# A change to a kernel

A Trainium2 kernel in raw Bass. Each change is traced through the code before it is run; then its result is given, and at the end why.

## The inputs

The reference program's inputs, by name, type and shape:

~~~text
L0_attn_x: float32 [32, 256, 128]
L0_attn_W_in: float32 [512, 128]
L0_attn_conv_w: float32 [256, 1, 4]
L0_attn_conv_b: float32 [256]
L0_attn_W_x: float32 [288, 256]
L0_attn_W_dt: float32 [256, 256]
L0_attn_b_dt: float32 [256]
L0_attn_A_log: float32 [256, 16]
L0_attn_D: float32 [256]
L0_attn_W_out: float32 [128, 256]
L0_ffn_w_gate: float32 [128, 8]
L0_ffn_w1: float32 [8, 128, 256]
L0_ffn_w3: float32 [8, 128, 256]
L0_ffn_w2: float32 [8, 256, 128]
~~~

## The kernel

This version passes the check below. Parts that the changes do not touch are left out, as marked.

~~~python
import concourse.bass as bass
from concourse import mybir
from contextlib import ExitStack
F32 = mybir.dt.float32
F32R = mybir.dt.float32r
I32 = mybir.dt.int32
U32 = mybir.dt.uint32
ALU = mybir.AluOpType
ACT = mybir.ActivationFunctionType
AX_X = mybir.AxisListType.X
P = 128
BATCH, SEQ, D = 32, 256, 128
TOKENS = BATCH * SEQ
TILES = TOKENS // P
GROUP = 512
GROUPS = TOKENS // GROUP
GT = GROUP // P
SPG = GROUP // SEQ
INNER, STATE, TAPS = 256, 16, 4
HALVES = INNER // P
EXPERTS, HID, TOP_K = 8, 256, 2
SLOTS = 512
PAIRS = TOKENS * TOP_K
MOE_TILES = (PAIRS + EXPERTS * (SLOTS - 1)) // SLOTS
EPS = 1e-5
QUARTERS = 4
FILLED = 16 * 2 * GT
QT = TILES // QUARTERS
OWN, SHARE, HOME = D, D + 2, D + 4
ROW = D + 5
STEPS_A = 11
EXP_CAP = 40.0
SLOT3 = 3
REGION = TOKENS + SLOTS
CHUNKS = ((0, 1), (1, 1), (2, 2))
SETUP_AT = (5, 7, 9)
BLOCK = 2 * GT
BLOCKS = TILES // BLOCK
SUMS = (6, 7, 0, 1, 2, 3, 4, 5)
EARLY = (6, 7)
STORES = (0, 1, 2, 3, 4, 5, 6, 7)
OUTS = 4
CHAIN = 7
def block_kernel(nc, x, W_in, conv_w, conv_b, W_x, W_dt, b_dt, A_log, D_skip, W_out,
                 w_gate, w1, w3, w2, out):
    xs_dram = nc.dram_tensor("moe_in", (EXPERTS * REGION, ROW), F32, kind="Internal").ap()
    yt_dram = nc.dram_tensor("moe_out", (PAIRS, D), F32, kind="Internal").ap()
    ctx = ExitStack()
    with ctx:
        def sb(name, shape, dt=F32):
            return ctx.enter_context(nc.sbuf_tensor(name, shape, dt))
        def pb(name):
            return ctx.enter_context(nc.psum_tensor(name, [P, 2 * GROUP], F32))
        def sem(name):
            return ctx.enter_context(nc.semaphore(name))
        xacc = sb("xacc", [P, TILES, D])
        xnT = sb("xnT", [P, TOKENS])
        xn = sb("xn", [P, TILES * ROW])
        xn_row = xn[:, :].rearrange("p (t r) -> p t r", r=ROW)
        WinT = sb("WinT", [P, 2 * INNER])
        Wc = sb("Wc", [P, HALVES, INNER])
        WgB = sb("WgB", [P, 4, P])
        WoT = sb("WoT", [P, HALVES, D])
        cw = sb("cw", [P, HALVES, TAPS])
        cb = sb("cb", [P, HALVES])
# ... lines 66 to 69 left out
        ident = sb("ident", [P, P])
        slot_u = sb("slot_u", [P, TOP_K, TILES], U32)
        eid_i = sb("eid_i", [P, MOE_TILES], I32)
        src_i = sb("src_i", [P, MOE_TILES], I32)
# ... lines 74 to 76 left out
        bdt05 = sb("bdt05", [P, HALVES])
        chosen = sb("chosen", [P, TOP_K, TILES, EXPERTS])
        sf = sb("sf", [P, TOP_K, TILES])
        zrow = sb("zrow", [P, 1, ROW])
        tile_r = sb("tile_r", [P, MOE_TILES])
        mine = sb("mine", [P, GT, TOP_K])
        part = sb("part", [P, GT, TOP_K])
        slot_p = sb("slot_p", [P, 2, GT])
        acc = sb("acc", [P, HALVES, GROUP])
        xc = sb("xc", [P, SLOT3, HALVES, GROUP])
        sz = sb("sz", [P, SLOT3, HALVES, GROUP])
# ... lines 88 to 92 left out
        ybuf = sb("ybuf", [P, HALVES, GROUP])
        y2 = sb("y2", [P, HALVES, GROUP])
# ... lines 95 to 98 left out
        xlo = sb("xlo", [P, 2, SLOTS], F32R)
        def in_xn(at, n):
            return xn[:, at:at + n]
        w13 = [in_xn(512 * b, 512) for b in range(2)]
# ... lines 103 to 107 left out
        def flat(t):
            return t.rearrange("p a b -> p (a b)")
# ... lines 110 to 137 left out
        def je(t):
            return t.rearrange("p (j e) -> p j e", e=EXPERTS)
        L = je(hbuf[:, 0, :])
# ... lines 141 to 155 left out
        PA, PB, PC, PD = pb("PA"), pb("PB"), pb("PC"), pb("PD")
# ... lines 157 to 172 left out
        s_lcp = sem("s_lcp")
# ... lines 174 to 177 left out
        s_slot = sem("s_slot")
# ... lines 179 to 186 left out
        s_xc = sem("s_xc")
        s_sz = sem("s_sz")
        s_u = sem("s_u")
        s_g = sem("s_g")
# ... lines 191 to 193 left out
        s_dt = sem("s_dt")
        s_th = sem("s_th")
        s_al = sem("s_al")
        s_thg = sem("s_thg")
        s_ch = sem("s_ch")
        s_y2 = sem("s_y2")
        s_out = sem("s_out")
        s_add = sem("s_add")
# ... lines 202 to 220 left out
        s_got = [sem(f"s_got_{k}") for k in range(BLOCKS)]
        s_store = sem("s_store")
        x_q = x.rearrange("b l d -> (b l) d").rearrange("(q j p) d -> q p j d", q=QUARTERS, p=P)
        out_t = out.rearrange("b l d -> (b l) d").rearrange("(j p) d -> p j d", p=P)
        yt_b = yt_dram.rearrange("(b k p j) d -> p b k j d", k=TOP_K, p=P, j=BLOCK)
        ctx.enter_context(nc.allow_non_contiguous_dma(reason="three vectors of 256 elements"))
        block = ctx.enter_context(nc.Block())
        def mixer(eng, step, first, last):
            def whole(g):
                step(g, g % SLOT3, g + 1 < GROUPS, 0 <= g < GROUPS, 1 <= g <= GROUPS, g >= 2)
            start = max(first, 2)
            for g in range(first, min(start, last)):
                whole(g)
            turns = max(min(last, GROUPS - 1) - start, 0) // SLOT3
            if turns:
                with eng.Fori(0, turns) as i:
                    for k in range(SLOT3):
                        step(i * SLOT3 + (start + k), (start + k) % SLOT3, True, True, True, True)
            for g in range(start + turns * SLOT3, last):
                whole(g)
        @block.sync
        def _(sp):
            for q in range(QUARTERS):
                if q == 0:
                    sp.dma_start(xacc[:, 0:QT // 2, :], x_q[q][:, 0:QT // 2]).then_inc(s_x0, 16)
                    sp.dma_start(xacc[:, QT // 2:QT, :], x_q[q][:, QT // 2:QT]).then_inc(s_x[q], 16)
                else:
                    sp.dma_start(xacc[:, q * QT:(q + 1) * QT, :], x_q[q]).then_inc(s_x[q], 16)
                if q == 0:
                    sp.dma_start(wg[:, :], w_gate).then_inc(s_wg, 16)
# ... lines 251 to 260 left out
            def entry(table, t, last):
                at = slice(t, t + 1) if isinstance(t, int) else bass.ds(t, 1)
                return sp.value_load(table[0:1, at], min_val=0, max_val=last)
# ... lines 264 to 278 left out
            def load_down(t, b, first):
                e = entry(eid_i, t, EXPERTS - 1)
                if not first:
                    sp.wait_ge(s_y, t - 1)
                sp.dma_start(w2b[b].rearrange("p (o k d) -> p o k d", o=1, k=HALVES),
                             w2[bass.ds(e, 1)].rearrange("e (k p) d -> p e k d", p=P)).then_inc(s_w2[b], 16)
# ... lines 285 to 289 left out
                             zrow[:, :, :].broadcast_to([P, GT, ROW])).then_inc(s_fill, 16)
            sp.wait_ge(s_fill, 16 * EXPERTS)
            sp.wait_ge(s_scat, 16 * TOP_K * TILES)
            load_up(0, 0, True)
            load_down(0, 0, True)
            load_up(1, 1, True)
            load_down(1, 1, True)
            load_up(2, 0, False)
            load_up(3, 1, False)
            with sp.Fori(0, (MOE_TILES - 5) // 2) as i:
                load_down(i * 2 + 2, 0, False)
                load_up(i * 2 + 4, 0, False)
                load_down(i * 2 + 3, 1, False)
                load_up(i * 2 + 5, 1, False)
            t = MOE_TILES - 3
            load_down(t, 0, False)
            load_up(t + 2, 0, False)
            load_down(t + 1, 1, False)
            load_down(t + 2, 0, False)
            for k in STORES:
                sp.wait_ge(s_got[k], 16 * TOP_K)
                sp.wait_ge(s_add, 2 * k + 3)
                at = slice(k * BLOCK, (k + 1) * BLOCK)
                sp.dma_start(out_t[:, at], xacc[:, at]).then_inc(s_store, 16)
            sp.wait_ge(s_store, 16 * BLOCKS)
        @block.gpsimd
        def _(gp):
            gp.memset(ident[:, :], 0.0).then_inc(s_cst, 1)
            gp.memset(tri, 0.0).then_inc(s_cst, 1)
            gp.memset(ones_pp, 1.0).then_inc(s_cst, 1)
            gp.memset(inv16, 1.0 / STATE).then_inc(s_cst, 1)
            gp.memset(ones64, 1.0).then_inc(s_cst, 1)
            gp.iota(iot[:, 0:128], [[0, EXPERTS], [SLOTS, 16]], base=0, channel_multiplier=0).then_inc(s_cst, 1)
            gp.iota(iot[:, 128:128 + EXPERTS], [[-1, EXPERTS]], base=EXPERTS, channel_multiplier=0).then_inc(s_cst, 1)
            gp.iota(iot[:, 256:256 + MOE_TILES], [[1, MOE_TILES]], base=0, channel_multiplier=0).then_inc(s_cst, 1)
            gp.iota(iot[:, 320:320 + EXPERTS], [[REGION, EXPERTS]], base=0, channel_multiplier=0).then_inc(s_cst, 1)
            gp.iota(iot[:, 136:136 + TILES], [[TOP_K * P * BLOCK, BLOCKS], [1, BLOCK]], base=0, channel_multiplier=BLOCK).then_inc(s_cst, 1)
            gp.iota(iot[:, 200:201], [[0, 1]], base=PAIRS, channel_multiplier=1).then_inc(s_cst, 1)
            gp.wait_ge(s_cst, 11)
            gp.affine_select(out=ident[:, :], in_=ident[:, :], compare_op=ALU.not_equal, fill=1.0,
                             base=0, pattern=[[-1, P]], channel_multiplier=1).then_inc(s_cst, 1)
            gp.affine_select(out=tri, in_=tri, compare_op=ALU.is_ge, fill=1.0,
                             base=0, pattern=[[-1, P]], channel_multiplier=1).then_inc(s_cst, 1)
            for n, (q0, qn) in enumerate(CHUNKS):
                gp.wait_ge(s_slot, n + 1)
                for j in range(q0 * QT, (q0 + qn) * QT):
                    for k in range(TOP_K):
                        gp.indirect_dma_start(xs_dram, bass.IndirectOffsetOnAxis(ap=slot_u[:, k, j:j + 1], axis=0),
                                              xn_row[:, j, :], None).then_inc(s_scat, 16)
            for t in range(MOE_TILES):
                gp.wait_ge(s_dst, t + 1)
                gp.wait_ge(s_yc, t + 1)
                for j in range(GT):
                    gp.indirect_dma_start(yt_dram, bass.IndirectOffsetOnAxis(ap=dst_u[:, t, j:j + 1], axis=0),
                                          yo[t % OUTS][:, j, :], None, bounds_check=PAIRS - 1, oob_is_err=False).then_inc(s_ys[t % OUTS], 16)
            for b in range(OUTS):
                gp.wait_ge(s_ys[b], 16 * GT * len(range(b, MOE_TILES, OUTS)))
            for pair in range(0, BLOCKS, 2):
                for c in range(TOP_K):
                    for k in SUMS[pair:pair + 2]:
                        if c:
                            gp.wait_ge(s_got[k], 16)
                        elif k not in EARLY:
                            gp.wait_ge(s_add, 2 * k + 3)
                        gp.dma_start(xacc[:, k * BLOCK:(k + 1) * BLOCK, :], yt_b[:, k, c],
                                     accum_op=ALU.add).then_inc(s_got[k], 16)
        @block.tensor
        def _(pe):
            def setup(r):
                if r == 0:
                    pe.wait_ge(s_wld, 16 * 10)
                    for a in range(4):
                        pe.transpose(PB[:, a * P:(a + 1) * P], win_raw[:, a, :], ident[:, :])
                    for kb in range(2):
                        for ob in range(2):
                            at = 512 + kb * 256 + ob * 128
                            last = pe.transpose(PB[:, at:at + P], wdt_raw[:, ob, kb * P:(kb + 1) * P], ident[:, :])
                elif r == 1:
                    pe.wait_ge(s_wcp, 2)
                    for ib in range(2):
                        pe.transpose(PB[:, ib * P:(ib + 1) * P], wo_raw[:, ib * P:(ib + 1) * P], ident[:, :])
                    for n, rows in enumerate((wxB, wxC)):
                        for ib in range(2):
                            at = 512 + (n * 2 + ib) * P
                            last = pe.matmul(PB[:, at:at + P], rows[:, ib * P:(ib + 1) * P], inv16, start=True, stop=True)
                else:
                    pe.wait_ge(s_wcp, 4)
                    for ib in range(2):
                        for kb in range(2):
                            last = pe.matmul(PB[:, ib * 256:(ib + 1) * 256], wx_raw[:, kb, ib * P:(ib + 1) * P],
                                             wdtT[:, kb, :], start=(kb == 0), stop=(kb == 1))
                last.then_inc(s_wtp, 1)
            pe.wait_ge(s_cst, 13)
            pe.wait_ge(s_wg, 16)
            def logits(g):
                pe.wait_ge(s_xnT, g + 1)
                q = g * GT // QT
                if q >= 2:
                    pe.wait_ge(s_lcp, q - 1)
                for j in range(GT * g, GT * g + GT):
                    at = (q + 1) % 2 * 512 + j * EXPERTS
                    last = pe.matmul(PC[:, at:at + EXPERTS], xnT[:, j * P:(j + 1) * P],
                                     wg[:, :], start=True, stop=True)
                last.then_inc(s_lg, 1)
            def ranks(n):
                q0, qn = CHUNKS[n]
                pe.wait_ge(s_msk, n + 1)
                m = msk[:, q0 * QT:(q0 + qn) * QT, :].rearrange("p j e -> p (j e)")
                at, to = q0 * QT * EXPERTS, (q0 + qn) * QT * EXPERTS
                pe.matmul(PD[:, at:to], tri, m, start=True, stop=True).then_inc(s_rk, 1)
                pe.matmul(PD[:, 512 + at:512 + to], ones_pp, m, start=True, stop=True).then_inc(s_rk, 1)
            def mix(g, slot, a, b, c, d):
                static = isinstance(g, int)
                if a:
                    src = xnT[:, bass.ds(g * GROUP + GROUP, GROUP)] if not static else \
                        xnT[:, (g + 1) * GROUP:(g + 2) * GROUP]
                    if not (static and g + 1 < 1):
                        pe.wait_ge(s_taps, g + 1)
                    for c_ in range(HALVES):
                        last = pe.matmul(PA[:, c_ * GROUP:(c_ + 1) * GROUP], WinT[:, c_ * P:(c_ + 1) * P], src,
                                         start=True, stop=True)
                    last.then_inc(s_xp, 1)
                if d:
                    pe.wait_ge(s_y2, g - 1)
                    if b:
                        pe.wait_ge(s_sz, g + 1)
                    else:
                        pe.wait_ge(s_add, g - 1)
                    for j in range(GT):
                        for k in range(HALVES):
                            last = pe.matmul(PB[:, j * D:(j + 1) * D], y2[:, k, j * P:(j + 1) * P], WoT[:, k, :],
                                             start=(k == 0), stop=(k == 1))
                    last.then_inc(s_out, 1)
                if b:
                    pe.wait_ge(s_xc, g + 1)
                    if not (static and g < 1):
                        pe.wait_ge(s_dt, g)
                    else:
                        pe.wait_ge(s_lcp, QUARTERS)
                    for c_ in range(HALVES):
                        for k in range(HALVES):
                            last = pe.matmul(PC[:, c_ * GROUP:(c_ + 1) * GROUP], Wc[:, k, c_ * P:(c_ + 1) * P],
                                             xc[:, slot, k, :], start=(k == 0), stop=(k == 1))
                    last.then_inc(s_u, 1)
                if a:
                    if not (static and g + 1 < 1):
                        pe.wait_ge(s_sz, g + 1)
                    if d:
                        pe.wait_ge(s_add, g)
                    for c_ in range(HALVES):
                        last = pe.matmul(PB[:, c_ * GROUP:(c_ + 1) * GROUP],
                                         WinT[:, INNER + c_ * P:INNER + (c_ + 1) * P], src, start=True, stop=True)
                    last.then_inc(s_z, 1)
                if b:
                    if not (static and g < 1):
                        pe.wait_ge(s_thg, g)
                    else:
                        pe.wait_ge(s_slot, len(CHUNKS))
                    for n in range(2):
                        for k in range(HALVES):
                            last = pe.matmul(PD[:, n * GROUP:(n + 1) * GROUP], WgB[:, n * 2 + k, :],
                                             xc[:, slot, k, :], start=(k == 0), stop=(k == 1))
                    last.then_inc(s_g, 1)
            for g in range(GROUPS):
                pe.wait_ge(s_xn, g + 1)
                if g >= 2:
                    pe.wait_ge(s_xnT, g - 1)
                for j in range(GT):
                    t = g * GT + j
                    at = (g % 2) * 512 + j * P
                    last = pe.transpose(PA[:, at:at + P], xn_row[:, t, 0:D], ident[:, :])
                last.then_inc(s_xt, 1)
                if g * GT % QT:
                    logits(g - 1)
                if (g + 1) * GT % QT == 0:
                    logits(g)
                if g in SETUP_AT:
                    setup(SETUP_AT.index(g))
                for n, (q0, qn) in enumerate(CHUNKS):
                    if g == (q0 + qn) * QT // GT - 1:
                        if n == len(CHUNKS) - 1:
                            pe.wait_ge(s_xnT, GROUPS)
                            pe.wait_ge(s_wcp, 8)
                            mixer(pe, mix, -1, 0)
                        ranks(n)
            pe.sem_inc(s_out, 1)
            mixer(pe, mix, 0, STEPS_A)
            def transp(t, n, b, first):
                pe.wait_ge(s_xs[b], n * 16 + 16)
                if not first:
                    pe.wait_ge(s_xhi, t)
                    pe.wait_ge(s_xlo, t)
                for j in range(GT):
                    last = pe.transpose(PD[:, j * P:(j + 1) * P], xs[b][:, j, 0:D], ident[:, :])
                last.then_inc(s_T, 1)
            def up(t, b, first):
                pe.wait_ge(s_wlo, t + 1)
                pe.wait_ge(s_xhi, t + 1)
                for m, (ps, free, done) in enumerate(((PA, s_sil, s_h1), (PB, s_hid, s_h3))):
                    if not first:
                        pe.wait_ge(free, t)
                    out_c = [ps[:, c_ * SLOTS:(c_ + 1) * SLOTS] for c_ in range(HALVES)]
                    w_c = [slice(m * HID + c_ * P, m * HID + (c_ + 1) * P) for c_ in range(HALVES)]
                    for o, at in zip(out_c, w_c):
                        pe.matmul(o, whi[:, b, at], xhi[:, b, :], start=True, stop=False)
                        pe.matmul(o, wlo[:, b, at], xhi[:, b, :], start=False, stop=False)
                    pe.wait_ge(s_xlo, t + 1)
                    for o, at in zip(out_c, w_c):
                        last = pe.matmul(o, whi[:, b, at], xlo[:, b, :], start=False, stop=True)
                    last.then_inc(done, 1)
            def down(t, n, b, first):
                pe.wait_ge(s_hid, t + 1)
                pe.wait_ge(s_w2[b], n * 16 + 16)
                if not first:
                    pe.wait_ge(s_yc, t)
                for j in range(GT):
                    for k in range(HALVES):
                        last = pe.matmul(PD[:, 512 + j * D:512 + (j + 1) * D],
                                         hid[b][:, k * SLOTS + j * P:k * SLOTS + (j + 1) * P],
                                         w2b[b][:, k * D:(k + 1) * D], start=(k == 0), stop=(k == 1))
                last.then_inc(s_y, 1)
            pe.wait_ge(s_thg, STEPS_A)
            pe.wait_ge(s_taps, STEPS_A + 1)
            pe.wait_ge(s_sz, STEPS_A + 1)
            pe.wait_ge(s_add, STEPS_A - 1)
            transp(0, 0, 0, True)
            up(0, 0, True)
            transp(1, 0, 1, False)
            up(1, 1, False)
            transp(2, 1, 0, False)
            down(0, 0, 0, True)
            with pe.Fori(0, (MOE_TILES - 3) // 2) as i:
                up(i * 2 + 2, 0, False)
                transp(i * 2 + 3, i + 1, 1, False)
                down(i * 2 + 1, i, 1, False)
                up(i * 2 + 3, 1, False)
                transp(i * 2 + 4, i + 2, 0, False)
                down(i * 2 + 2, i + 1, 0, False)
            t = MOE_TILES - 1
            up(t, 0, False)
            down(t - 1, (t - 1) // 2, 1, False)
            down(t, t // 2, 0, False)
            pe.wait_ge(s_sil, MOE_TILES)
            pe.wait_ge(s_hid, MOE_TILES)
            pe.wait_ge(s_yc, MOE_TILES)
            mixer(pe, mix, STEPS_A, GROUPS + 2)
        @block.scalar
        def _(act):
            act.preload_act_table_set("sqrt_and_others")
            def setup(r):
                act.wait_ge(s_wtp, r + 1)
                if r == 0:
                    act.activation(WinT[:, :], PB[:, 0:512], ACT.Copy).then_inc(s_wcp, 1)
                    act.activation(wdtT, PB[:, 512:1024].rearrange("p (a b) -> p a b", a=2), ACT.Copy).then_inc(s_wcp, 1)
                elif r == 1:
                    act.activation(WoT[:, :, :], PB[:, 0:256].rearrange("p (a b) -> p a b", a=2), ACT.Copy,
                                   scale=-0.125).then_inc(s_wcp, 1)
                    act.activation(WgB[:, :, :], PB[:, 512:1024].rearrange("p (a b) -> p a b", a=4),
                                   ACT.Copy).then_inc(s_wcp, 1)
                else:
                    act.activation(Wc[:, :, :], PB[:, 0:512].rearrange("p (a b) -> p a b", a=2),
                                   ACT.Copy).then_inc(s_wcp, 1)
                    act.activation(dsk8[:, :], dsk[:, :], ACT.Copy, scale=-8.0).then_inc(s_wcp, 1)
                    act.activation(nbdt[:, :], bdt[:, :], ACT.Copy, scale=-1.0).then_inc(s_wcp, 1)
                    act.activation(bdt05[:, :], bdt[:, :], ACT.Copy, scale=0.05).then_inc(s_wcp, 1)
            def softmax_exp(n):
                q0, qn = CHUNKS[n]
                J = slice(q0 * QT, (q0 + qn) * QT)
                act.preload_act_table_set("natural_log_exp_and_others")
                act.wait_ge(s_dlt, n + 1)
                act.activation(den[:, J], dlt[:, J], ACT.Exp).then_inc(s_edl, 1)
            for q in range(QUARTERS):
                act.wait_ge(s_var, q + 1)
                act.activation(std, var, ACT.Sqrt).then_inc(s_std, 1)
                if 0 < q < QUARTERS - 1:
                    softmax_exp(q - 1)
                    act.preload_act_table_set("sqrt_and_others")
                for g in range(q * GROUPS // QUARTERS, (q + 1) * GROUPS // QUARTERS):
                    act.wait_ge(s_xt, g + 1)
                    act.activation(xnT[:, g * GROUP:(g + 1) * GROUP], PA[:, (g % 2) * 512:(g % 2) * 512 + 512],
                                   ACT.Copy).then_inc(s_xnT, 1)
                    if g - 1 in SETUP_AT:
                        setup(SETUP_AT.index(g - 1))
            def mix(g, slot, a, b, c, d):
                static = isinstance(g, int)
                nxt = (slot + 1) % SLOT3
                if not (b or c):
                    act.preload_act_table_set("silu_and_others")
                if a:
                    act.wait_ge(s_xp, g + 2)
                    if not (static and g + 1 < 1):
                        act.wait_ge(s_xc, g + 1)
                    for c_ in range(HALVES):
                        last = act.activation(acc[:, c_, :], PA[:, c_ * GROUP:(c_ + 1) * GROUP], ACT.Identity,
                                              bias=cb[:, c_:c_ + 1], scale=cw[:, c_, TAPS - 1:TAPS])
                    last.then_inc(s_tap0, 1)
                if c:
                    act.wait_ge(s_dt, g)
                    if not (static and g < 2):
                        act.wait_ge(s_ch, g * CHAIN - 2 * CHAIN + 1)
                    for c_ in range(HALVES):
                        last = act.activation(th[:, c_, :], ebuf[:, c_, :], ACT.Tanh, scale=0.05,
                                              bias=bdt05[:, c_:c_ + 1])
                    last.then_inc(s_th, 1)
                    act.wait_ge(s_th, g)
                    if not (static and g < 2):
                        act.wait_ge(s_ch, g * CHAIN - 2 * CHAIN + 5)
                    act.activation(al[:, :, :], th[:, :, :], ACT.Copy, bias=0.5, scale=0.5).then_inc(s_al, 1)
                if b:
                    act.preload_act_table_set("natural_log_exp_and_others")
                    act.wait_ge(s_u, g + 1)
                    if not (static and g < 1):
                        act.wait_ge(s_th, g)
                    for c_ in range(HALVES):
                        last = act.activation(ebuf[:, c_, :], PC[:, c_ * GROUP:(c_ + 1) * GROUP], ACT.Abs,
                                              bias=bdt[:, c_:c_ + 1])
                    last.then_inc(s_abs, 1)
                    act.wait_ge(s_abs, g + 1)
                    act.activation(ebuf[:, :, :], ebuf[:, :, :], ACT.Exp, scale=-1.0).then_inc(s_exp, 1)
                    act.wait_ge(s_exp, g + 1)
                    act.activation(ebuf[:, :, :], ebuf[:, :, :], ACT.Ln, bias=1.0).then_inc(s_ln, 1)
                    act.preload_act_table_set("silu_and_others")
                if a:
                    act.wait_ge(s_z, g + 2)
                    act.activation(sz[:, nxt].rearrange("p a b -> p (a b)"), PB[:, :], ACT.Silu).then_inc(s_sz, 1)
                if b:
                    act.wait_ge(s_g, g + 1)
                    act.activation(thg[:, slot].rearrange("p a b -> p (a b)"), PD[:, :], ACT.Tanh,
                                   scale=0.5).then_inc(s_thg, 1)
                if a:
                    act.wait_ge(s_taps, g + 2)
                    act.activation(xc[:, nxt], acc[:, :, :], ACT.Silu).then_inc(s_xc, 1)
            mixer(act, mix, -1, 0)
            softmax_exp(2)
# ... lines 624 to 626 left out
            def round_w(t, n, b, first):
                act.wait_ge(s_w13[b], n * 32 + 32)
                if not first:
                    act.wait_ge(s_h3, t - 1)
                act.activation(whi[:, b, :], w13[b], ACT.Copy).then_inc(s_whi, 1)
            def round_x(t, b):
                act.wait_ge(s_T, t + 1)
                act.activation(xhi[:, b, :], PD[:, 0:512], ACT.Copy).then_inc(s_xhi, 1)
            def gate(t, first):
                act.wait_ge(s_h1, t + 1)
                if not first:
                    act.wait_ge(s_hid, t)
                act.activation(sil, PA[:, :], ACT.Silu).then_inc(s_sil, 1)
            def tile_step(t, n, b, more):
                if more:
                    round_w(t + 1, n + b, 1 - b, False)
                gate(t, False)
                if more:
                    round_x(t + 1, 1 - b)
# ... lines 646 to 664 left out
        def _(ve):
            count = [0]
            def link(ins):
                count[0] += 1
                ins.then_inc(s_dve, 1)
                ve.wait_ge(s_dve, count[0])
            ve.sem_inc(s_add, 1)
            def statistics(q):
                ve.wait_ge(s_x[q] if q else s_x0, 16)
                for j in range(QT):
                    if q == 0 and j == QT // 2:
# ... lines 676 to 680 left out
                link(last)
                ve.tensor_scalar(var, mv[:, :, 1], EPS, None, ALU.add).then_inc(s_var, 1)
                ve.wait_ge(s_var, q + 1)
                ve.wait_ge(s_std, q + 1)
# ... lines 685 to 689 left out
            def scale(q, first=0, last_g=QT // GT):
                for j in range(first * GT, last_g * GT):
                    t = q * QT + j
                    last = ve.tensor_scalar(xn_row[:, t, 0:D], xacc[:, t, :], mv[:, j, 0:1], rst[:, j:j + 1],
                                            ALU.subtract, ALU.mult)
                    if j % GT == GT - 1:
                        last.then_inc(s_xn, 1)
                ve.wait_ge(s_xn, q * QT // GT + last_g)
            def norm(q):
                statistics(q)
                scale(q)
            def pick(logit, best, oh, t_, c_, shape):
                rev_b = rev.unsqueeze(1).broadcast_to(shape)
                link(ve.reduce_max(best, logit, AX_X))
                link(ve.tensor_tensor(t_, logit, best.unsqueeze(2).broadcast_to(shape), ALU.is_equal))
                link(ve.tensor_tensor(t_, t_, rev_b, ALU.mult))
                link(ve.reduce_max(c_, t_, AX_X))
                link(ve.tensor_tensor(oh, rev_b, c_.unsqueeze(2).broadcast_to(shape), ALU.is_equal))
            def take_logits(q):
                ve.wait_ge(s_lg, (q + 1) * QT // GT)
                at, Q = (q + 1) % 2 * 512, slice(q * QT, (q + 1) * QT)
                ve.tensor_copy(L[:, Q, :], je(PC[:, at:at + 512])[:, Q, :]).then_inc(s_lcp, 1)
            def chunk(n):
                q0, qn = CHUNKS[n]
                return q0 * QT, qn * QT, slice(q0 * QT, (q0 + qn) * QT)
            def choose(n):
                j0, jn, J = chunk(n)
                shape = [P, jn, EXPERTS]
                ve.wait_ge(s_lcp, (j0 + jn) // QT)
                pick(L[:, J, :], m1[:, J], oh1[:, J, :], tmp[:, J, :], xn_row[:, J, OWN], shape)
                link(ve.scalar_tensor_tensor(L2[:, J, :], oh1[:, J, :], -3.0e38, L[:, J, :], ALU.mult, ALU.add))
                pick(L2[:, J, :], m2[:, J], oh2[:, J, :], tmp[:, J, :], xn_row[:, J, OWN + 1], shape)
                ve.tensor_tensor(msk[:, J, :], oh1[:, J, :], oh2[:, J, :], ALU.add).then_inc(s_msk, 1)
                ve.tensor_tensor(dlt[:, J], m2[:, J], m1[:, J], ALU.subtract).then_inc(s_dlt, 1)
            def place(n):
# ... lines 725 to 738 left out
                ve.wait_ge(s_edl, n + 1)
                link(ve.tensor_scalar(c1[:, J], den[:, J], 1.0, None, ALU.add))
                link(ve.reciprocal(xn_row[:, J, SHARE], c1[:, J]))
                link(ve.tensor_tensor(xn_row[:, J, SHARE + 1], xn_row[:, J, SHARE], den[:, J], ALU.mult))
                ve.tensor_copy(slot_u[:, :, J], sf[:, :, J]).then_inc(s_slot, 1)
            def chain(g, slot, part):
                prv = (slot + 2) % SLOT3
                gates = thg[:, prv]
                def step(ins):
                    ins.then_inc(s_ch, 1)
                def after(n):
                    ve.wait_ge(s_ch, g * CHAIN - CHAIN + n)
                if part == 0:
                    ve.wait_ge(s_th, g)
                    step(ve.scalar_tensor_tensor(gbuf[:, :, :], th[:, :, :], -1.0, xc[:, prv], ALU.add, ALU.mult))
                    ve.wait_ge(s_al, g)
                    step(ve.tensor_scalar(al[:, :, :], al[:, :, :], 0.01, 0.99, ALU.max, ALU.min))
                elif part == 1:
                    after(2)
                    step(ve.memset(al[:, :, :].rearrange("p a (s l) -> p a s l", s=SPG)[:, :, :, 0], 0.0))
                    ve.wait_ge(s_thg, g)
                    step(ve.scalar_tensor_tensor(gbuf[:, :, :], gates[:, 0:1, :].broadcast_to([P, HALVES, GROUP]), 1.0,
                                                 gbuf[:, :, :], ALU.add, ALU.mult))
                elif part == 2:
                    after(4)
                    step(ve.tensor_tensor_scan(hbuf[:, :, :].rearrange("p a b -> p (a b)"),
                                               al[:, :, :].rearrange("p a b -> p (a b)"),
                                               gbuf[:, :, :].rearrange("p a b -> p (a b)"), 0.0, ALU.mult, ALU.add))
                elif part == 3:
                    after(5)
                    step(ve.scalar_tensor_tensor(ybuf[:, :, :], gates[:, 1:2, :].broadcast_to([P, HALVES, GROUP]), 1.0,
                                                 hbuf[:, :, :], ALU.add, ALU.mult))
                else:
                    after(6)
                    for c_ in range(HALVES):
                        last = ve.scalar_tensor_tensor(ybuf[:, c_, :], xc[:, prv, c_, :], dsk8[:, c_:c_ + 1],
                                                       ybuf[:, c_, :], ALU.mult, ALU.add)
                    step(last)
                    after(7)
                    ve.wait_ge(s_out, g)
                    ve.tensor_tensor(y2[:, :, :], ybuf[:, :, :], sz[:, prv], ALU.mult).then_inc(s_y2, 1)
            def softplus(g):
                ve.wait_ge(s_ln, g + 1)
                for c_ in range(HALVES):
                    last = ve.scalar_tensor_tensor(ebuf[:, c_, :], PC[:, c_ * GROUP:(c_ + 1) * GROUP],
                                                   nbdt[:, c_:c_ + 1], ebuf[:, c_, :], ALU.max, ALU.add)
                last.then_inc(s_dt, 1)
            def tap(g, j, c_):
                if c_ == 0:
                    if j == 1:
                        ve.wait_ge(s_tap0, g + 2)
                    else:
                        ve.wait_ge(s_cv, g * 2 + j + 1)
                a_v = acc[:, c_, :].rearrange("p (s l) -> p s l", s=SPG)[:, :, j:SEQ]
                p_v = PA[:, c_ * GROUP:(c_ + 1) * GROUP].rearrange("p (s l) -> p s l", s=SPG)
                ins = ve.scalar_tensor_tensor(a_v, p_v[:, :, 0:SEQ - j], cw[:, c_, TAPS - 1 - j:TAPS - j],
                                              a_v, ALU.mult, ALU.add)
                if c_ == HALVES - 1:
                    ins.then_inc(s_taps if j == TAPS - 1 else s_cv, 1)
            def add_out(g):
                static = isinstance(g, int)
                ve.wait_ge(s_out, g)
                if static and (g - 2) // 2 in EARLY:
                    ve.wait_ge(s_got[(g - 2) // 2], 16 * TOP_K)
                at = bass.ds(g * GT - 2 * GT, GT) if not static else slice((g - 2) * GT, (g - 1) * GT)
                ve.tensor_tensor(xacc[:, at, :], PB[:, 0:GROUP].rearrange("p (j d) -> p j d", j=GT),
                                 xacc[:, at, :], ALU.add).then_inc(s_add, 1)
            def mix(g, slot, a, b, c, d):
                if a:
                    tap(g, 1, 0)
                    tap(g, 1, 1)
                if d:
                    add_out(g)
                if c:
                    chain(g, slot, 0)
                if a:
                    tap(g, 2, 0)
                if c:
                    chain(g, slot, 1)
                if a:
                    tap(g, 2, 1)
                if c:
                    chain(g, slot, 2)
                if a:
                    tap(g, 3, 0)
                if c:
                    chain(g, slot, 3)
                if a:
                    tap(g, 3, 1)
                if c:
                    chain(g, slot, 4)
                if b:
                    softplus(g)
            def mix_before_experts(g, slot, a, b, c, d):
                tap(g, 1, 0)
                tap(g, 1, 1)
                add_out(g)
                chain(g, slot, 0)
                for j in (2, 3):
                    tap(g, j, 0)
                    tap(g, j, 1)
                softplus(g)
# ... lines 841 to 887 left out
            ve.tensor_copy(eid_i[:, :], eid_f).then_inc(s_eid, 1)
            ve.tensor_scalar(tile_r[:, :], eid_f, -1.0, float(EXPERTS), ALU.mult, ALU.add).then_inc(s_tab, 1)
            mixer(ve, mix, 0, 1)
            ve.wait_ge(s_tab, 1)
            ve.wait_ge(s_slot, len(CHUNKS))
            ve.wait_ge(s_eid, 1)
            mixer(ve, mix, 1, STEPS_A - 1)
            mixer(ve, mix_before_experts, STEPS_A - 1, STEPS_A)
            def low(t, b, first):
                ve.wait_ge(s_xhi, t + 1)
                if not first:
                    ve.wait_ge(s_h3, t - 1)
                ve.tensor_tensor(xlo[:, b, :], PD[:, 0:512], xhi[:, b, :].bitcast(F32), ALU.subtract).then_inc(s_xlo, 1)
            def glu(t, b, first):
                ve.wait_ge(s_h3, t + 1)
                ve.wait_ge(s_sil, t + 1)
                if not first:
                    ve.wait_ge(s_y, t - 1)
                ve.tensor_tensor(hid[b], sil, PB[:, :], ALU.mult).then_inc(s_hid, 1)
            def low_w(t, b, first):
                ve.wait_ge(s_whi, t + 1)
                if not first:
                    ve.wait_ge(s_h3, t - 1)
                ve.tensor_tensor(wlo[:, b, :], w13[b], whi[:, b, :].bitcast(F32), ALU.subtract).then_inc(s_wlo, 1)
            def tile_at(t):
                return slice(t, t + 1) if isinstance(t, int) else bass.ds(t, 1)
            def match(t, n, b, first):
                ve.wait_ge(s_xs[b], n * 16 + 16)
                if not first:
                    ve.wait_ge(s_part, t)
                    ve.wait_ge(s_dst, t)
                ve.tensor_tensor(mine[:, :, :], xs[b][:, :, OWN:OWN + TOP_K],
                                 tile_r[:, tile_at(t)].unsqueeze(2).broadcast_to([P, GT, TOP_K]),
                                 ALU.is_equal).then_inc(s_mine, 1)
            def share(t, b, first):
                ve.wait_ge(s_mine, t + 1)
                if not first:
                    ve.wait_ge(s_ps, t)
                ve.tensor_tensor(part[:, :, :], mine[:, :, :], xs[b][:, :, SHARE:SHARE + TOP_K],
                                 ALU.mult).then_inc(s_part, 1)
                ve.scalar_tensor_tensor(dst_u[:, tile_at(t), :], mine[:, :, 1].unsqueeze(1), float(P * BLOCK),
                                        xs[b][:, :, HOME].unsqueeze(1), ALU.mult, ALU.add).then_inc(s_dst, 1)
            def sum_p(t, b, first):
                ve.wait_ge(s_part, t + 1)
                if not first:
                    ve.wait_ge(s_yc, t - 1)
                ve.reduce_sum(slot_p[:, b, :], part[:, :, :], AX_X).then_inc(s_ps, 1)
            def scale_y(t, b, ring, used):
                ve.wait_ge(s_y, t + 1)
                ve.wait_ge(s_ps, t + 1)
                if used is not None:
                    ve.wait_ge(s_ys[ring], used * (16 * GT))
                ve.tensor_tensor(yo[ring], PD[:, 512:1024].rearrange("p (j d) -> p j d", j=GT),
                                 slot_p[:, b, :].unsqueeze(2).broadcast_to([P, GT, D]), ALU.mult).then_inc(s_yc, 1)
            def tile_step_v(t, n, b, ring, used, early=False, last=False):
                if not last:
                    low_w(t + 1, 1 - b, early and t == 0)
                glu(t, b, early)
                if not last:
                    match(t + 1, n + b, 1 - b, False)
                    low(t + 1, 1 - b, early and t == 0)
                    share(t + 1, 1 - b, False)
                if not (early and t == 0):
                    scale_y(t - 1, 1 - b, ring, used)
                if not last:
                    sum_p(t + 1, 1 - b, early and t == 0)
            def static_step_v(t):
                u = t - 1
                tile_step_v(t, t // 2, t % 2, u % OUTS, u // OUTS if u >= OUTS else None, t < 2, t == MOE_TILES - 1)
            match(0, 0, 0, True)
            share(0, 0, True)
            sum_p(0, 0, True)
            low_w(0, 0, True)
            held = STEPS_A - 1
            low(0, 0, True)
            chain(held, held % SLOT3, 1)
            for t in range(2):
                static_step_v(t)
                chain(held, held % SLOT3, 2 + t)
            static_step_v(2)
            chain(held, held % SLOT3, 4)
            opening = 2 * OUTS - 1
            turns = (MOE_TILES - 1 - opening) // OUTS
            for t in range(3, opening):
                static_step_v(t)
            with ve.Fori(0, turns) as i:
                for k in range(OUTS):
                    u = opening - 1 + k
                    tile_step_v(i * OUTS + (opening + k), i * (OUTS // 2) + (opening + k) // 2, (opening + k) % 2,
                                u % OUTS, i + u // OUTS)
            for t in range(opening + turns * OUTS, MOE_TILES):
                static_step_v(t)
            t = MOE_TILES - 1
            scale_y(t, t % 2, t % OUTS, t // OUTS)
            for g in range(STEPS_A, GROUPS + 2):
                mix(g, g % SLOT3, g + 1 < GROUPS, g < GROUPS, g <= GROUPS, True)
_INS = ['L0_attn_x', 'L0_attn_W_in', 'L0_attn_conv_w', 'L0_attn_conv_b', 'L0_attn_W_x', 'L0_attn_W_dt',
        'L0_attn_b_dt', 'L0_attn_A_log', 'L0_attn_D', 'L0_attn_W_out', 'L0_ffn_w_gate', 'L0_ffn_w1',
        'L0_ffn_w3', 'L0_ffn_w2']
_OUTS = [((BATCH, SEQ, D), 'float32')]
def kernel(**inputs):
    import numpy as _np
    import concourse.bacc as _bacc
    from concourse import mybir as _mybir
    from concourse.bass_utils import run_bass_kernel_spmd as _run
    nc = _bacc.Bacc("TRN2", target_bir_lowering=False, num_devices=1)
    arrays, args = {}, []
    for name in _INS:
        a = _np.ascontiguousarray(inputs[name])
        arrays[f"in_{name}_dram"] = a
        args.append(nc.dram_tensor(f"in_{name}_dram", a.shape, _mybir.dt.from_np(a.dtype), kind="ExternalInput").ap())
    for i, (shape, dtype) in enumerate(_OUTS):
        dt = _mybir.dt.from_np(_np.dtype(dtype))
        args.append(nc.dram_tensor(f"out_{i}_dram", shape, dt, kind="ExternalOutput").ap())
    block_kernel(nc, *args)
    r = _run(nc, [arrays], core_ids=[0])
    return r.results[0]["out_0_dram"]
~~~

## The check

Each version is built for the chip and then run in the instruction-level simulator with its race detector on. The run must end, and the outputs must be finite and agree with the reference within bounds. A version can fail by a data race, a semaphore race, a deadlock, NaN or inf, wrong values, a read of memory that it has not written, or a refusal by the build. The simulator fills memory that was never written with NaN and refuses most reads of bytes that still belong to an earlier tile.

## Change 1, to the kernel above

~~~diff
--- before.py
+++ after.py
@@ -38,7 +38,7 @@
 BLOCKS = TILES // BLOCK
 SUMS = (6, 7, 0, 1, 2, 3, 4, 5)
 EARLY = (6, 7)
-STORES = (0, 1, 2, 3, 4, 5, 6, 7)
+STORES = (0, 1, 2, 3, 4, 5, 6)
 OUTS = 4
 CHAIN = 7
 def block_kernel(nc, x, W_in, conv_w, conv_b, W_x, W_dt, b_dt, A_log, D_skip, W_out,
@@ -311,7 +311,12 @@
                 sp.wait_ge(s_add, 2 * k + 3)
                 at = slice(k * BLOCK, (k + 1) * BLOCK)
                 sp.dma_start(out_t[:, at], xacc[:, at]).then_inc(s_store, 16)
-            sp.wait_ge(s_store, 16 * BLOCKS)
+            last = ((TILES - BLOCK, GT), (TILES - GT, 2), (TILES - 2, 2))
+            sp.wait_ge(s_got[BLOCKS - 1], 16 * TOP_K)
+            for n, (j, jn) in enumerate(last):
+                sp.wait_ge(s_add, GROUPS + n)
+                sp.dma_start(out_t[:, j:j + jn], xacc[:, j:j + jn]).then_inc(s_store, 16)
+            sp.wait_ge(s_store, 16 * (len(STORES) + len(last)))
         @block.gpsimd
         def _(gp):
             gp.memset(ident[:, :], 0.0).then_inc(s_cst, 1)
@@ -398,6 +403,41 @@
                 at, to = q0 * QT * EXPERTS, (q0 + qn) * QT * EXPERTS
                 pe.matmul(PD[:, at:to], tri, m, start=True, stop=True).then_inc(s_rk, 1)
                 pe.matmul(PD[:, 512 + at:512 + to], ones_pp, m, start=True, stop=True).then_inc(s_rk, 1)
+            def gates(g, slot, b):
+                static = isinstance(g, int)
+                if not (static and g < 1):
+                    pe.wait_ge(s_thg, g)
+                else:
+                    pe.wait_ge(s_slot, len(CHUNKS))
+                for n in range(2):
+                    for k in range(HALVES):
+                        last = pe.matmul(PD[:, n * GROUP:(n + 1) * GROUP], WgB[:, n * 2 + k, :],
+                                         xc[:, slot, k, :], start=(k == 0), stop=(k == 1))
+                last.then_inc(s_g, 1)
+            def out(g, slot, b):
+                static = isinstance(g, int)
+                pe.wait_ge(s_y2, g - 1)
+                if b:
+                    pe.wait_ge(s_sz, g + 1)
+                else:
+                    pe.wait_ge(s_add, g - 1)
+                for j in range(GT):
+                    for k in range(HALVES):
+                        last = pe.matmul(PB[:, j * D:(j + 1) * D], y2[:, k, j * P:(j + 1) * P], WoT[:, k, :],
+                                         start=(k == 0), stop=(k == 1))
+                last.then_inc(s_out, 1)
+            def project(g, slot, b):
+                static = isinstance(g, int)
+                pe.wait_ge(s_xc, g + 1)
+                if not (static and g < 1):
+                    pe.wait_ge(s_dt, g)
+                else:
+                    pe.wait_ge(s_lcp, QUARTERS)
+                for c_ in range(HALVES):
+                    for k in range(HALVES):
+                        last = pe.matmul(PC[:, c_ * GROUP:(c_ + 1) * GROUP], Wc[:, k, c_ * P:(c_ + 1) * P],
+                                         xc[:, slot, k, :], start=(k == 0), stop=(k == 1))
+                last.then_inc(s_u, 1)
             def mix(g, slot, a, b, c, d):
                 static = isinstance(g, int)
                 if a:
@@ -410,27 +450,9 @@
                                          start=True, stop=True)
                     last.then_inc(s_xp, 1)
                 if d:
-                    pe.wait_ge(s_y2, g - 1)
-                    if b:
-                        pe.wait_ge(s_sz, g + 1)
-                    else:
-                        pe.wait_ge(s_add, g - 1)
-                    for j in range(GT):
-                        for k in range(HALVES):
-                            last = pe.matmul(PB[:, j * D:(j + 1) * D], y2[:, k, j * P:(j + 1) * P], WoT[:, k, :],
-                                             start=(k == 0), stop=(k == 1))
-                    last.then_inc(s_out, 1)
+                    out(g, slot, b)
                 if b:
-                    pe.wait_ge(s_xc, g + 1)
-                    if not (static and g < 1):
-                        pe.wait_ge(s_dt, g)
-                    else:
-                        pe.wait_ge(s_lcp, QUARTERS)
-                    for c_ in range(HALVES):
-                        for k in range(HALVES):
-                            last = pe.matmul(PC[:, c_ * GROUP:(c_ + 1) * GROUP], Wc[:, k, c_ * P:(c_ + 1) * P],
-                                             xc[:, slot, k, :], start=(k == 0), stop=(k == 1))
-                    last.then_inc(s_u, 1)
+                    project(g, slot, b)
                 if a:
                     if not (static and g + 1 < 1):
                         pe.wait_ge(s_sz, g + 1)
@@ -441,15 +463,7 @@
                                          WinT[:, INNER + c_ * P:INNER + (c_ + 1) * P], src, start=True, stop=True)
                     last.then_inc(s_z, 1)
                 if b:
-                    if not (static and g < 1):
-                        pe.wait_ge(s_thg, g)
-                    else:
-                        pe.wait_ge(s_slot, len(CHUNKS))
-                    for n in range(2):
-                        for k in range(HALVES):
-                            last = pe.matmul(PD[:, n * GROUP:(n + 1) * GROUP], WgB[:, n * 2 + k, :],
-                                             xc[:, slot, k, :], start=(k == 0), stop=(k == 1))
-                    last.then_inc(s_g, 1)
+                    gates(g, slot, b)
             for g in range(GROUPS):
                 pe.wait_ge(s_xn, g + 1)
                 if g >= 2:
@@ -532,7 +546,20 @@
             pe.wait_ge(s_sil, MOE_TILES)
             pe.wait_ge(s_hid, MOE_TILES)
             pe.wait_ge(s_yc, MOE_TILES)
-            mixer(pe, mix, STEPS_A, GROUPS + 2)
+            mixer(pe, mix, STEPS_A, GROUPS - 1)
+            g = GROUPS - 1
+            project(g, g % SLOT3, True)
+            out(g, g % SLOT3, True)
+            gates(g, g % SLOT3, True)
+            out(g + 1, (g + 1) % SLOT3, False)
+            pe.wait_ge(s_add, GROUPS)
+            for h in range(2):
+                pe.wait_ge(s_y2, GROUPS + h)
+                for j in range(2 * h, 2 * h + 2):
+                    for k in range(HALVES):
+                        last = pe.matmul(PB[:, j * D:(j + 1) * D], y2[:, k, j * P:(j + 1) * P], WoT[:, k, :],
+                                         start=(k == 0), stop=(k == 1))
+                last.then_inc(s_out, 1)
         @block.scalar
         def _(act):
             act.preload_act_table_set("sqrt_and_others")
@@ -776,7 +803,12 @@
                     step(last)
                     after(7)
                     ve.wait_ge(s_out, g)
-                    ve.tensor_tensor(y2[:, :, :], ybuf[:, :, :], sz[:, prv], ALU.mult).then_inc(s_y2, 1)
+                    if part == 4:
+                        ve.tensor_tensor(y2[:, :, :], ybuf[:, :, :], sz[:, prv], ALU.mult).then_inc(s_y2, 1)
+                    else:
+                        for h in range(2):
+                            at = slice(h * SEQ, (h + 1) * SEQ)
+                            ve.tensor_tensor(y2[:, :, at], ybuf[:, :, at], sz[:, prv, :, at], ALU.mult).then_inc(s_y2, 1)
             def softplus(g):
                 ve.wait_ge(s_ln, g + 1)
                 for c_ in range(HALVES):
@@ -979,8 +1011,44 @@
                 static_step_v(t)
             t = MOE_TILES - 1
             scale_y(t, t % 2, t % OUTS, t // OUTS)
-            for g in range(STEPS_A, GROUPS + 2):
-                mix(g, g % SLOT3, g + 1 < GROUPS, g < GROUPS, g <= GROUPS, True)
+            for g in range(STEPS_A, GROUPS - 2):
+                mix(g, g % SLOT3, True, True, True, True)
+            g = GROUPS - 2
+            slot = g % SLOT3
+            tap(g, 1, 0)
+            tap(g, 1, 1)
+            add_out(g)
+            chain(g, slot, 0)
+            tap(g, 2, 0)
+            chain(g, slot, 1)
+            tap(g, 2, 1)
+            chain(g, slot, 2)
+            tap(g, 3, 0)
+            tap(g, 3, 1)
+            softplus(g)
+            chain(g, slot, 3)
+            chain(g, slot, 4)
+            g = GROUPS - 1
+            slot = g % SLOT3
+            for part_ in range(3):
+                chain(g, slot, part_)
+            softplus(g)
+            chain(g, slot, 3)
+            add_out(g)
+            chain(g, slot, 4)
+            g = GROUPS
+            slot = g % SLOT3
+            for part_ in range(3):
+                chain(g, slot, part_)
+            add_out(g)
+            chain(g, slot, 3)
+            chain(g, slot, 5)
+            for h in range(2):
+                ve.wait_ge(s_out, GROUPS + 1 + h)
+                ve.wait_ge(s_got[BLOCKS - 1], 16 * TOP_K)
+                at = slice(TILES - GT + 2 * h, TILES - GT + 2 * h + 2)
+                ve.tensor_tensor(xacc[:, at, :], PB[:, h * 256:(h + 1) * 256].rearrange("p (j d) -> p j d", j=2),
+                                 xacc[:, at, :], ALU.add).then_inc(s_add, 1)
 _INS = ['L0_attn_x', 'L0_attn_W_in', 'L0_attn_conv_w', 'L0_attn_conv_b', 'L0_attn_W_x', 'L0_attn_W_dt',
         'L0_attn_b_dt', 'L0_attn_A_log', 'L0_attn_D', 'L0_attn_W_out', 'L0_ffn_w_gate', 'L0_ffn_w1',
         'L0_ffn_w3', 'L0_ffn_w2']
~~~

### Trace

1. The hunks in order.
   - `STORES` loses 7.
   - Sync: three stores of block 7 in `out_t`/`xacc`, gated by `s_got[7]` and `s_add` 16, 17, 18; the final `s_store` total changes.
   - PE: the mix parts become `gates` (PD), `out` (PB), `project` (PC); `mix` calls them.
   - PE tail: `mixer` stops at 15; g=15 and 16 are written out; the last output group is two halves into `PB[:, 0:512]`, on `s_y2` and `s_out`.
   - Vector `chain`: part 5 writes `y2` in two halves, with two `s_y2` increments.
   - Vector tail: steps 14, 15 and 16 reordered; the last add is two halves of `PB[:, 0:512]` into `xacc`.

2. Constants: GROUPS=16, GT=4, TILES=64, BLOCKS=8, STEPS_A=11, CHAIN=7. `ve.sem_inc(s_add, 1)` starts at 1 and `add_out(2)` makes 2, so `add_out(g)` leaves `s_add` at g. `pe.sem_inc(s_out, 1)` likewise makes `out(g)` leave `s_out` at g. `chain(g, .., 4)` leaves `s_y2` at g.

3. Are the stores gated on the right adds? n=0 takes tiles 56..59 (group 14) at `s_add` 16, left by `add_out(16)`, which writes `slice(56, 60)`. n=1 takes tiles 60,61 at 17 and n=2 takes 62,63 at 18, matching the vector slices `TILES - GT + 2*h`. Total `s_store`: 16*(7+3)=160 from seven loop stores and three tail stores. `s_got[7]` reaches 32 because 7 is in `EARLY`, whose accumulating DMAs do not wait on `s_add`; so no cycle arises there.

4. Does the PE `mixer` split cover each step once? `mixer(pe, mix, 11, 15)`: turns = (min(15,15)-11)//3 = 1, so the loop does 11, 12, 13 and the static tail does 14 with a=b=c=d=True. Then 15 and 16 and the final halves are explicit. The bodies of the three helpers repeat the removed lines, waits included.

5. Does the reorder at g=15 deadlock? PE `project(15)` waits `s_xc` 16 and `s_dt` 15. The vector engine at g=14 issues `tap(14,3,1)` (`s_taps` 16, needed for `s_xc` 16) and then `softplus(14)` (`s_dt` 15), neither of which needs `out(15)`. `out(15)` waits `s_y2` 14 from `chain(14,..,4)`, whose `s_out` 14 comes from PE step 14. At g=15 `softplus(15)` needs `s_ln` 16, hence `s_u` 16 from `project(15)`, already issued ahead. `add_out(15)` needs `s_out` 15, and `out(16)` then needs `s_y2` 15 and `s_add` 15. All of these are earlier on the other queue. Nothing circular appears.

6. Do the scalar waits on `s_ch` still count? Chain 14 covers counts 92..98. ScalarE at g=15 waits 15*7-14+1=92 and 96; 96 is the scan, `chain(14,..,2)`, issued before `softplus(14)`. At g=16 it waits 99 and 103, met by chain 15 parts 0 and 2, before `softplus(15)`. Part 5 falls into the `else` and still makes the seventh step. The scalar tail call itself is left out.

7. Are PC and PD safe under the new order? `project(15)` overwrites PC after `s_dt` 15, when `softplus(14)` has finished reading; ScalarE's Abs precedes that through `s_ln`. `gates(15)` overwrites PD after `s_thg` 15, ScalarE's completed read for group 14. Both carry their waits.

8. Does splitting `y2` race with PE? Vector half h writes columns `h*256 .. h*256+255`; PE for h reads tiles 2h and 2h+1, the same columns, after `s_y2` 16+h. While PE reads the first half the vector engine writes only the second half's bytes. The old `y2` of group 14 was read by `out(16)`, and `ve.wait_ge(s_out, 16)` precedes the write. The new `[P, 2, 256]` operands are SBUF slices with equal shapes.

9. PE on PB before the halves: `out(15)` waits `s_sz` 16, so ScalarE has read the z values; `out(16)` waits `s_add` 15; `pe.wait_ge(s_add, GROUPS)` holds the halves until `add_out(16)` has read PB.

10. What orders the second PE half against the vector read of the first? `PB` is 1024 fp32 per partition, 4096 bytes, two banks of 2 KiB. Half 0 writes columns 0..255 and half 1 columns 256..511: both lie in bank 0, over all 128 partitions. Vector reads `PB[:, 0:256]` after `s_out` 17. PE's half 1 is gated only by `pe.wait_ge(s_y2, 17)`.

11. Can that wait hold half 1 back? `s_y2` 17 is incremented by the second `y2` product in `chain(16,..,5)`, issued before the vector engine enters the add loop. It does not depend on the first add. No `s_add` 17 wait stands between the PE halves. So after `s_out` 17, PE may run the four half-1 matmuls (j=2,3; k=0,1) while the vector `tensor_tensor` reads bank 0. The opposite order has no edge either: the read of half 0 does not wait for `s_out` 18.

12. Do disjoint columns excuse it? The Trainium skill's PSUM page says a TensorE write and a VectorE read in the same bank and quadrant collide even at different addresses, that colliding reads mostly get wrong data, and that guarding must be by bank and quadrant. Here every quadrant is shared.
    The kernel itself heeds this: `logits` waits `s_lcp` q-1 before reusing a bank, though q=0 uses columns 0..127 and q=2 columns 256..383 of it. That wait has no byte overlap to protect. The tail has no counterpart.

13. Does the second half's `start=True` damage half 0? It clears bits over bank 0, not data, and half 0's groups have already stopped. The values would survive; only the concurrent access is at fault.

14. New names: `out` and `gates` in the PE function are local, and `out_t` was formed outside. The final `last` there is assigned before use. `part_` avoids the buffer `part`. No build objection appears.

15. Weighing: counts, coverage and cycles hold. The one fault is PE half 1 writing bank 0 with no order against the vector read of half 0 in the same bank. Forecast: a PSUM bank conflict reported as a data race at the tail.

Verdict before the run: it fails with a data race (chance of passing: 12 in 100).

### Result

The version failed with a data race.

~~~text
PsumBankConflict: PSUM bank conflict (core 0): DVE READ(PB) and the earlier PE WRITE(PB) both use PSUM bank 2, partitions 0-31, and nothing orders them: the earlier instruction is PE instruction #1408 and engine DVE is only synchronized with PE instructions through #1404.
Prior Instruction I-2329 :  PE Matmult out=[dt.float32@PB_set+384:[[1024, 128], [1, 128]]] in=[dt.float32@WoT_set+128:[[256, 128], [1, 128]], dt.float32@y2_set+896:[[1024, 128], [1, 128]]] start_tensor_calc=False stop_tensor_calc=True tile_size=(128, 128) tile_position=(0, 0)  update:S[s_out]++1
Current Instruction I-4237 : DVE TensorTensor wait:S[s_got_7]>=32 out=[dt.float32@xacc_set+7680:[[8192, 128], [1, 256]]] in=[dt.float32@PB_set:[[1024, 128], [1, 256]], dt.float32@xacc_set+7680:[[8192, 128], [1, 256]]] op=AluOpType.add  update:S[s_add]++1
~~~

## Trying a fix

Steps 10 and 11 found it: PE #1408 ends half 1 (`PB_set+384`, bank 2), while DVE, synchronized through #1404, reads half 0. A repair must separate the halves; PB's second bank is free after `s_sz` 16, so moving half 1 there needs no wait.

~~~diff
--- before.py
+++ after.py
@@ -557,6 +557,7 @@
                 pe.wait_ge(s_y2, GROUPS + h)
                 for j in range(2 * h, 2 * h + 2):
+                    at = h * 256 + j * D
                     for k in range(HALVES):
-                        last = pe.matmul(PB[:, j * D:(j + 1) * D], y2[:, k, j * P:(j + 1) * P], WoT[:, k, :],
+                        last = pe.matmul(PB[:, at:at + D], y2[:, k, j * P:(j + 1) * P], WoT[:, k, :],
                                          start=(k == 0), stop=(k == 1))
                 last.then_inc(s_out, 1)
@@ -1048,5 +1049,5 @@
                 ve.wait_ge(s_got[BLOCKS - 1], 16 * TOP_K)
                 at = slice(TILES - GT + 2 * h, TILES - GT + 2 * h + 2)
-                ve.tensor_tensor(xacc[:, at, :], PB[:, h * 256:(h + 1) * 256].rearrange("p (j d) -> p j d", j=2),
+                ve.tensor_tensor(xacc[:, at, :], PB[:, h * GROUP:h * GROUP + 256].rearrange("p (j d) -> p j d", j=2),
                                  xacc[:, at, :], ALU.add).then_inc(s_add, 1)
 _INS = ['L0_attn_x', 'L0_attn_W_in', 'L0_attn_conv_w', 'L0_attn_conv_b', 'L0_attn_W_x', 'L0_attn_W_dt',
~~~

Half 1 now writes and is read at columns 512 to 767 of `PB`, a bank apart from half 0, so the two engines no longer share one there. The bank's last printed user, the Silu read of `PB`, is ordered by `s_sz` 16 in `out(15)`. No count changes. A fault elsewhere in the reordered tail, hidden by the early stop, remains the main risk. Chance of passing: 90 in 100.

The patched version passed the check.

The pass confirms that a bank each for the halves cures the fault (the patched version was not run on a chip), and the check found no second fault of the reordered tail behind it. No wait was added, so the second half's matmuls may still overlap the first half's add. Nothing of the change is given up, and the printed code shows no other place to mend.

## Why change 1 failed

The deciding rule is on the Trainium skill's PSUM page: two engines must be ordered per bank and quadrant, not per address. The page measures such pairs on trn2, with wrong data read, so a chip is open to harm when the two overlap in time. Before the change one `s_out` increment followed all eight matmuls of the last group, and no PE write to `PB` came after it.

The trace in hindsight. The forecast was right. Steps 10 and 11 decided it, and step 12 supplied the rule and, from `logits`, the kernel's own guard for disjoint columns. Step 6 leaves the scalar tail call unseen; the patched version keeps those lines unchanged and passes, so the waits there hold in the simulator.

To carry over. When one PSUM result is split into halves so that VectorE or ScalarE drains the first while TensorE fills the second, check that the halves lie in different 2 KiB banks or different 32-partition quadrants, or that a wait separates them; disjoint columns of one bank and quadrant are not enough.
